# A change to a kernel

A Trainium2 kernel in Tile for eight cores. Each change is traced through the code before it is run; then its result is given, and at the end why.

## The inputs

From the reference program:

~~~python
kernel_name = 'mk_seq_preln_d2_jaxref_r8_9781be'
~~~

The reference program's inputs, by name, type and shape, before any split over the cores:

~~~text
L0_attn_x: bfloat16 [8, 256, 128]
L0_attn_Wqa: bfloat16 [128, 64]
L0_attn_Wqb: bfloat16 [64, 128]
L0_attn_Wkva: bfloat16 [128, 32]
L0_attn_Wkvb: bfloat16 [32, 64]
L0_attn_Wout: bfloat16 [128, 128]
L0_attn_bout: bfloat16 [128]
L0_ffn_W1: bfloat16 [8, 128, 512]
L0_ffn_b1: bfloat16 [8, 512]
L0_ffn_W2: bfloat16 [8, 512, 128]
L0_ffn_b2: bfloat16 [8, 128]
L0_ffn_gate_W: bfloat16 [128, 8]
L0_ffn_shared_W: bfloat16 [128, 128]
L0_ffn_shared_b: bfloat16 [128]
L0_ffn_gamma: bfloat16 [128]
L0_ffn_beta: bfloat16 [128]
L1_attn_norm_w: bfloat16 [128]
L1_attn_Wq: bfloat16 [128, 128]
L1_attn_Wk: bfloat16 [128, 128]
L1_attn_Wv: bfloat16 [128, 128]
L1_attn_Wo: bfloat16 [128, 128]
L1_attn_Wu: bfloat16 [128, 128]
L1_ffn_gate_w: bfloat16 [128, 8]
L1_ffn_gate_b: bfloat16 [8]
L1_ffn_w1: bfloat16 [8, 128, 512]
L1_ffn_b1: bfloat16 [8, 512]
L1_ffn_w2: bfloat16 [8, 512, 128]
L1_ffn_b2: bfloat16 [8, 128]
~~~

## The kernel

This version passes the check below. Parts that the changes do not touch are left out, as marked.

~~~python
import numpy as np
import ml_dtypes
from contextlib import ExitStack
import concourse.bass as bass
import concourse.tile as tile
from concourse import mybir
F32 = mybir.dt.float32
BF = mybir.dt.bfloat16
ALU = mybir.AluOpType
AF = mybir.ActivationFunctionType
AX = mybir.AxisListType
P = 128
def input_shard_spec():
    return {"L0_attn_x": (("core_a", "core_b", "hbm"), None, None)}
def _const_bf():
    i = np.arange(P)
    maskq = np.where(i[None, :] > i[:, None], -30000.0, 0.0)
    same = (i[:, None] // 32) == (i[None, :] // 32)
    cum = (same & (i[:, None] <= i[None, :])).astype(float)
    seg = ((i[:, None] // 32) == np.arange(4)[None, :]) / 32.0
    blk = ((i[:, None] // 8) == np.arange(16)[None, :]).astype(float)
    blk = np.repeat(blk[:, :, None], 9, axis=2).reshape(P, 144)
# ... lines 23 to 50 left out
def kernel(tc, ins, outs):
    nc = tc.nc
    V, S, G, T, SY = nc.vector, nc.scalar, nc.gpsimd, nc.tensor, nc.sync
    ET = mybir.EngineType
# ... lines 55 to 61 left out
    es = ExitStack()
    with tc.tile_pool(name="sb", bufs=1) as sb, tc.tile_pool(name="wk", bufs=2) as wk, es:
        made = {}
        def st(shape, dt, name):
            if name not in made:
                made[name] = sb.tile(shape, dt, name=name)
            return made[name]
# ... lines 69 to 73 left out
        def phase(**tags):
            close_phase()
            ph_["n"] += 1
            ph_["stack"] = ExitStack()
            ph_["ps"] = ph_["stack"].enter_context(
                tc.tile_pool(name=f"ps{ph_['n']}", bufs=1, space=bass.MemoryType.PSUM, reuse_waits="tile"))
            ph_["tags"] = tags
        def bank(name, tag="b", dt=F32):
            return ph_["ps"].tile([P, 512 if dt == F32 else 1024], dt, name=name, tag=tag, bufs=ph_["tags"][tag])
        es.enter_context(tc.manual_schedule(engines={ET.Activation, ET.PE, ET.DVE}))
        es.callback(close_phase)
        phase(b=8)
        x0 = st([P, 2, P], BF, "x0")
# ... lines 87 to 109 left out
        W1, W2, B2 = [], [], []
# ... lines 111 to 116 left out
        nw = st([P, 1], BF, "nw")
# ... lines 118 to 136 left out
        def c_(k):
            a, b = co[k]
            return cb[:, a:b]
# ... lines 140 to 143 left out
        G.affine_select(out=identt[:], in_=onesb[:], pattern=[[-1, P]], compare_op=ALU.is_equal, fill=0.0,
                        base=0, channel_multiplier=1)
        ident = identt[:]
        keep = st([P, P], BF, "keep")
        negj = st([P, P], BF, "negj")
        V.memset(negj[:], -1.0 / P)
        epst = st([P, 2], F32, "epst")
        V.memset(epst[:, 0:1], 1e-5)
        V.memset(epst[:, 1:2], 1e-11)
        eps5, eps11 = epst[:, 0:1], epst[:, 1:2]
        S.preload_act_table_set("natural_log_exp_and_others")
        def stats_a(x, i, name):
            mv = st([P, 2, 2], F32, name + "mv")
            b6 = wk.tile([P, 6], F32, name=f"{name}b6{i}", tag="b6", bufs=4)
            V.bn_stats(out=b6[:], in_=x[:, i, :])
            V.bn_aggr(out=mv[:, i, :], in_=b6[:])
            return mv
        def rsqrt(mv, i, name, scale=1.0, bias=None):
            rs = st([P, 2], F32, name + "rs")
            ln_ = wk.tile([P, 1], F32, name=f"{name}ln{i}", tag="ln_", bufs=4)
            S.activation(out=ln_[:], in_=mv[:, i, 1:2], func=AF.Ln, scale=scale, bias=eps5 if bias is None else bias)
            S.activation(out=rs[:, i:i + 1], in_=ln_[:], func=AF.Exp, scale=-0.5)
            return rs
        def warm(n, tag="b"):
            ph_["w"] = ph_.get("w", 0) + 1
            d = bank(f"warm{ph_['w']}", tag)
            for _ in range(n):
                T.matmul(d[:], lhsT=ident, rhs=W1[0][:, 0, :], start=True, stop=True, skip_group_check=True)
        def transposes(name, srcs, tag="b"):
            pt = bank(name, tag, BF)
            for k, s_ in enumerate(srcs):
                T.transpose(out=pt[:, k * P:(k + 1) * P], in_=s_, identity=ident)
            return pt
# ... lines 177 to 185 left out
        G.affine_select(out=keep[:], in_=onesb[:], pattern=[[1, P]], compare_op=ALU.is_ge, fill=0.0,
                        base=0, channel_multiplier=-1)
        keep64 = st([P, 64], BF, "keep64")
# ... lines 189 to 192 left out
        mv0 = [stats_a(x0, i, "a") for i in range(2)][0]
        S.copy(out=xT[:], in_=pxt[:, 0:256])
# ... lines 195 to 204 left out
        G.tensor_copy(out=qd, in_=q4)
        G.tensor_copy(out=wc[64:96, 128:160].rearrange("p (g d) -> p g d", g=4), in_=k4[:, :, :, 0])
        G.tensor_copy(out=wc[64:96, 320:352].rearrange("p (g d) -> p g d", g=4), in_=k4[:, :, :, 1])
        V.tensor_copy(out=wah[:], in_=pw[:, 0:96])
        V.tensor_copy(out=qsd[:, :, :, 0::2], in_=q4[:, :, :, 1::2])
        V.tensor_tensor(out=wal[:], in0=pw[:, 0:96], in1=wah[:], op=ALU.subtract)
        V.tensor_copy(out=qsd[:, :, :, 1::2], in_=q4[:, :, :, 0::2])
        V.tensor_copy(out=ksd[:, :, 0::2], in_=k4[:, :, 1::2, 0])
        V.tensor_copy(out=ksd[:, :, 1::2], in_=k4[:, :, 0::2, 0])
        pqa = bank("pqa")
        T.matmul(pqa[0:96, 0:256], lhsT=wah[:], rhs=xT[:], start=True, stop=False)
        T.matmul(pqa[0:96, 0:256], lhsT=wal[:], rhs=xT[:], start=False, stop=True)
        for i in range(2):
            rs0 = rsqrt(mv0, i, "a")
        qah = st([96, 256], BF, "qah")
        qal = st([96, 256], BF, "qal")
        V.tensor_copy(out=qah[:], in_=pqa[0:96, 0:256])
        V.tensor_tensor(out=qal[:], in0=pqa[0:96, 0:256], in1=qah[:], op=ALU.subtract)
        cst = st([P, 2, 16], F32, "cst")
        rot = st([P, 2, 2, 160], F32, "rot")
# ... lines 225 to 281 left out
        def attn0(check):
# ... lines 283 to 287 left out
            def scores(u):
                p, g = u
                s2 = bank(f"s{p}{g}", "s")
                r = slice(32 * g, 32 * g + 32)
                if p < 2:
                    T.matmul(s2[:], lhsT=kT[r, 0:P], rhs=qT[r, 2 * p:2 * p + 2, :].rearrange("p j t -> p (j t)"),
                             start=True, stop=True)
                else:
                    T.matmul(s2[:], lhsT=kT[r, P:256], rhs=qT[r, :, P:256], start=True, stop=True)
                pT = pTs[u] = wk.tile([P, 512], BF, name=f"pT{p}{g}", tag="pT", bufs=12)
                S.activation(out=pT[:], in_=s2[:], func=AF.Exp, scale=float(8 ** -0.5))
                if p < 2:
                    v_ = pT[:].rearrange("p (j i t) -> p j i t", j=2, i=2)[:, :, 0, :]
                else:
                    v_ = pT[:].rearrange("p (j t) -> p j t", j=4)
                masks[u] = (v_, 2 if p < 2 else 4)
            def mask(u):
                v_, n = masks[u]
                kp = keep[:].unsqueeze(1).to_broadcast([P, n, P])
                if check:
                    V.tensor_tensor(out=v_, in0=v_, in1=kp, op=ALU.mult)
                else:
                    V.scalar_tensor_tensor(out=v_, in0=v_, scalar=1e30, in1=kp, op0=ALU.min, op1=ALU.mult)
            def values(u):
                p, g = u
                pT = pTs[u]
                first = u == (0, 0)
                for jj in range(2 if p < 2 else 4):
                    h = 4 * g + jj + (2 * p if p < 2 else 0)
                    if p < 2:
                        b = 2 * jj * P
                        T.matmul(o_ps[0][:, h, :], lhsT=pT[:, b:b + P], rhs=vau[:, 0, g, :],
                                 start=first and jj == 0, stop=True, skip_group_check=True)
                        T.matmul(o_ps[1][:, h, :], lhsT=pT[:, b + P:b + 256], rhs=vau[:, 0, g, :],
                                 start=first and jj == 0, stop=False, skip_group_check=True)
                    else:
                        T.matmul(o_ps[1][:, h, :], lhsT=pT[:, jj * P:(jj + 1) * P], rhs=vau[:, 1, g, :],
                                 start=False, stop=True, skip_group_check=True)
# ... lines 326 to 328 left out
            px = [None, None]
            mv = [None]
            def finish(i):
                V.reciprocal(out=rsum[:, i, :], in_=o_ps[i][:, :, 8])
                V.tensor_tensor(out=ob[:, i, :].rearrange("p (h d) -> p h d", d=8), in0=o_ps[i][:, :, 0:8],
                                in1=rsum[:, i, :].unsqueeze(2).to_broadcast([P, 16, 8]), op=ALU.mult)
            def project(i):
                pt = transposes(f"pot{i}", [ob[:, i, :]], "s")
                (V.tensor_copy if i else S.copy)(out=oT[:, i, :], in_=pt[:, 0:P])
                px[i] = bank(f"px{i}", "s")
                T.matmul(px[i][:, 0:P], lhsT=oT[:, i, :], rhs=wout[:], start=True, stop=True)
            def residual(i):
                V.tensor_tensor(out=x1[:, i, :], in0=px[i][:, 0:P], in1=xp[:, i, :], op=ALU.add)
            U = units
            for k in range(6):
                scores(U[k])
            for k in range(0, 12, 2):
                mask(U[k])
                if k == 8:
                    finish(0)
                mask(U[k + 1])
                values(U[k])
                values(U[k + 1])
                if k + 6 < 12:
                    scores(U[k + 6])
                    scores(U[k + 7])
                if k == 8:
                    project(0)
            residual(0)
            mv = stats_a(x1, 0, "f0")
            finish(1)
            project(1)
            return mv, residual
        def sums_ok():
            rsum = made["rsum"]
            ok = st([P, 2, 32], F32, "ok")
            rs_ = rsum[:].rearrange("p i h -> p (i h)")
            V.tensor_scalar(out=ok[:, 0], in0=rs_, scalar1=1e-30, scalar2=None, op0=ALU.is_gt)
            V.scalar_tensor_tensor(out=ok[:, 1], in0=rs_, scalar=1e30, in1=ok[:, 0], op0=ALU.is_lt, op1=ALU.mult)
            okb = st([P, 1], BF, "okb")
            V.tensor_reduce(out=okb[:], in_=ok[:, 1], axis=AX.X, op=ALU.min)
            return okb
# ... lines 371 to 395 left out
        def ffn_front(l, x, gate_w, mv, residual, fill, after_gate):
# ... lines 397 to 401 left out
            rs = st([P, 2], F32, f"f{l}rs")
            def evict(dst, pt, i):
                if l == 0:
                    V.tensor_copy(out=dst[:, i * P:(i + 1) * P], in_=pt[:, 0:P])
                else:
                    V.tensor_copy(out=dst[:].rearrange("p (q m) -> p q m", q=2)[:, :, 64 * i:64 * i + 64],
                                  in_=pt[:, 0:P].rearrange("p (m q) -> p q m", q=2))
            def norm(i):
                m_, r_ = mv[:, i, 0:1], rs[:, i:i + 1]
                V.tensor_scalar(out=hh[:, i, :], in0=x[:, i, :], scalar1=m_, scalar2=r_, op0=ALU.subtract, op1=ALU.mult)
                G.tensor_scalar(out=hf[:, i, :], in0=x[:, i, :], scalar1=m_, scalar2=r_, op0=ALU.subtract, op1=ALU.mult)
                G.tensor_tensor(out=hl[:, i, :], in0=hf[:, i, :], in1=hh[:, i, :], op=ALU.subtract)
            rsqrt(mv, 0, f"f{l}")
            norm(0)
            residual(1)
            phase(y=2, h=5, m=1)
            stats_a(x, 1, f"f{l}")
            rsqrt(mv, 1, f"f{l}")
            if l == 0:
                S.preload_act_table_set("gelu_and_others")
            evict(hT, transposes(f"ph{l}0", [hh[:, 0, :]], "y"), 0)
            norm(1)
            fill()
            evict(hT, transposes(f"ph{l}1", [hh[:, 1, :]], "y"), 1)
            early = [ffn_w1(l, hT, 0)]
            for i in range(2):
                evict(hlT, transposes(f"pl{l}{i}", [hl[:, i, :]], "y"), i)
            top = st([P, 2, 8], F32, f"top{l}")
            lgs = st([P, 2, 8], F32, f"lgs{l}")
# ... lines 431 to 445 left out
        def ffn_w1(l, hT, e, mid=None):
            hs = [wk.tile([P, 2, 256], BF, name=f"hE{l}{e}{a}", tag="hE", bufs=8) for a in range(2)]
            pHs = [None, None]
            def mm(a):
                pHs[a] = bank(f"pH{l}{e}{a}", "h")
                for k in range(2):
                    c = 2 * a + k
                    T.matmul(pHs[a][:, k * 256:(k + 1) * 256], lhsT=W1[l][:, e, c * P:(c + 1) * P], rhs=hT[:], start=True, stop=True)
            def act(a):
                for k in range(2):
                    b = b1T[:, l, 4 * e + 2 * a + k:4 * e + 2 * a + k + 1]
                    o = pHs[a][:, k * 256:(k + 1) * 256]
                    if l == 0 or a == 0 or e < 3:
                        S.activation(out=hs[a][:, k, :], in_=o, func=AF.Gelu if l == 0 else AF.Relu, bias=b)
                    else:
                        V.tensor_scalar(out=hs[a][:, k, :], in0=o, scalar1=b, scalar2=0.0, op0=ALU.add, op1=ALU.max)
            mm(0)
            mm(1)
            act(0)
            if mid is not None:
                mid()
            act(1)
            return hs
        def ffn_w2(l, e, hs, comb, acc, dst):
            for i in range(2):
                py = bank(f"py{l}{e}{i}", "y")
                for c in range(4):
                    T.matmul(py[:, 0:P], lhsT=hs[c // 2][:, c % 2, i * P:(i + 1) * P], rhs=W2[l][:, e, c, :],
                             start=(c == 0), stop=(c == 3))
                V.scalar_tensor_tensor(out=dst[:, i, :], in0=py[:, 0:P], scalar=comb[:, i, e:e + 1],
                                       in1=acc[:, i, :], op0=ALU.mult, op1=ALU.add)
        def ffn_experts(l, hT, early, comb, first, acc, dst, hooks):
            hs = list(early)
            for e in range(8):
                ffn_w2(l, e, hs[e], comb, first if e == 0 else acc, dst if e == 7 else acc)
                if len(hs) < 8:
                    hs.append(ffn_w1(l, hT, len(hs)))
                for h in hooks.get(e, ()):
                    h()
        def b2_hooks(l, comb, acc):
            cbf = st([P, 2, 8], BF, f"cbf{l}")
            cT = st([8, 256], BF, f"cT{l}")
            t = {}
            def a():
                V.tensor_copy(out=cbf[:], in_=comb[:])
# ... lines 491 to 493 left out
                    T.transpose(out=t["p"][0:8, i * P:(i + 1) * P], in_=cbf[:, i, :], identity=ident)
            def c():
                V.tensor_copy(out=cT[:], in_=t["p"][0:8, 0:256])
                t["b"] = bank(f"pb{l}", "m")
                for i in range(2):
                    T.matmul(t["b"][:, i * P:(i + 1) * P], lhsT=cT[:, i * P:(i + 1) * P], rhs=B2[l][:], start=True, stop=True)
            def d():
                V.tensor_tensor(out=acc[:], in0=acc[:], in1=t["b"][:, 0:256].rearrange("p (i d) -> p i d", i=2), op=ALU.add)
            return {0: [a], 1: [b], 2: [c], 3: [d]}
        def ffn0(mv, residual, first):
            def fill():
                if first:
                    pb1 = bank("pb1", "h", BF)
                    for l in range(2):
                        T.transpose(out=pb1[:, l * 32:(l + 1) * 32], in_=b1s[:, l, :], identity=ident[0:32, 0:32])
                    S.copy(out=b1T[:].rearrange("p l c -> p (l c)"), in_=pb1[:, 0:64])
                warm(3, "h")
# ... lines 511 to 543 left out
            if first:
                t = {}
                def sums():
                    t["ok"] = sums_ok()
                def count():
                    t["pf"] = count_ok(t["ok"])
                def store():
                    V.tensor_copy(out=flag[:], in_=t["pf"][0:1, 0:1])
                def lw_t():
                    t["lw"] = transposes("plw", [lw[:, k, :] for k in range(5)], "m")
                def lw_out():
                    V.tensor_copy(out=lwT[:].rearrange("p k d -> p (k d)"), in_=t["lw"][:, 0:640])
                    V.tensor_copy(out=nwf[:], in_=nw[:])
                for k, f in [(0, sums), (3, count), (4, store), (4, lw_t), (5, lw_out)]:
                    hooks.setdefault(k, []).append(f)
            ffn_experts(0, hT, early, comb, shh, acc, acc, hooks)
            S.preload_act_table_set("natural_log_exp_and_others")
            x2 = st([P, 2, P], F32, "x2")
            mv = [stats_a(acc, i, "o") for i in range(2)][0]
            for i in range(2):
                rs = rsqrt(mv, i, "o")
            def scaled(i):
                V.scalar_tensor_tensor(out=x2[:, i], in0=acc[:, i], scalar=mv[:, i, 0:1], in1=gb[:, 0, :],
                                       op0=ALU.subtract, op1=ALU.mult)
            def added(i):
                V.scalar_tensor_tensor(out=x2[:, i], in0=x2[:, i], scalar=rs[:, i:i + 1], in1=x1b[:, i],
                                       op0=ALU.mult, op1=ALU.add)
            return x2, scaled, added
        lwT = st([P, 5, P], BF, "lwT")
        nwf = st([P, 1], F32, "nwf")
        def attn1(x2, scaled, added):
# ... lines 575 to 581 left out
            added(0)
            scaled(1)
            mv = stats_a(x2, 0, "c")
            added(1)
            stats_a(x2, 1, "c")
            for i in range(2):
                rx = rsqrt(mv, i, "cx", 1.0 + 1e-6, eps11)
            for i in range(2):
                rz = rsqrt(mv, i, "c")
            pts = []
            for i in range(2):
                V.tensor_scalar(out=xn[:, i], in0=x2[:, i], scalar1=mv[:, i, 0:1], scalar2=rx[:, i:i + 1],
                                op0=ALU.subtract, op1=ALU.mult)
                pts.append(transposes(f"pxn{i}", [xn[:, i]], "a"))
            for i in range(2):
                V.tensor_scalar(out=xnT[:, i], in0=pts[i][:, 0:P], scalar1=nwf[:, 0:1], scalar2=None, op0=ALU.mult)
            for i in range(2):
                V.tensor_scalar(out=zb[:, i], in0=x2[:, i], scalar1=mv[:, i, 0:1], scalar2=rz[:, i:i + 1],
                                op0=ALU.subtract, op1=ALU.mult)
                G.tensor_scalar(out=z[:, i], in0=x2[:, i], scalar1=mv[:, i, 0:1], scalar2=rz[:, i:i + 1],
                                op0=ALU.subtract, op1=ALU.mult)
            pqk = st([P, 2, 256], BF, "pqk")
            va2 = st([P, 2, 16, 9], BF, "va2")
            G.memset(va2[:], 1.0)
            pps, exs = [], []
            for i in range(2):
                pp = bank(f"pp{i}", "a")
                pps.append(pp)
                T.matmul(pp[:, 0:384], lhsT=xnT[:, i], rhs=lwT[:, 0:3].rearrange("p k d -> p (k d)"), start=True, stop=True)
                ex = wk.tile([P, 256], F32, name=f"ex{i}", tag="ex")
                exs.append(ex)
                S.activation(out=ex[:], in_=pp[:, 0:256], func=AF.Exp)
            for i in range(2):
                S.copy(out=va2[:, i, :, 0:8], in_=pps[i][:, 256:384].rearrange("p (h d) -> p h d", d=8))
            pzt = transposes("pzt", [zb[:, 0], zb[:, 1]], "b")
            pm = bank("pm", "l")
            for i in range(2):
                T.matmul(pm[:, 4 * i:4 * i + 4], lhsT=zb[:, i], rhs=c_("seg"), start=True, stop=True)
                T.matmul(pm[:, 128 + i * P:128 + (i + 1) * P], lhsT=c_("cum"), rhs=zb[:, i], start=True, stop=True)
            S.copy(out=zT[:].rearrange("p i t -> p (i t)"), in_=pzt[:, 0:256])
            mst = st([P, 8], BF, "mst")
            for i in range(2):
                V.tensor_scalar(out=exs[i][:], in0=exs[i][:], scalar1=1.0, scalar2=None, op0=ALU.min)
                V.scalar_tensor_tensor(out=pqk[:, i], in0=pps[i][:, 0:256], scalar=0.0, in1=exs[i][:], op0=ALU.max, op1=ALU.add)
                if i == 0:
                    V.tensor_copy(out=mst[:], in_=pm[:, 0:8])
            qTf = st([P, 2, P], BF, "qTf")
            kTf = st([P, 2, P], BF, "kTf")
            qm = st([P, 2, 4, P], BF, "qm")
            hmv = c_("hm").rearrange("p (j t) -> p j t", j=4)
            vflat = [va2[:, i].rearrange("p h d -> p (h d)") for i in range(2)]
            sbr = st([P, 7, 144], BF, "sbr")
            sbk = st([P, 7, 144], BF, "sbk")
            def qk_transposes(i):
                ptq = transposes(f"ptq{i}", [pqk[:, i, 0:P]], "b")
                ptk = transposes(f"ptk{i}", [pqk[:, i, P:256]], "b")
                V.tensor_tensor(out=qm[:, i], in0=ptq[:, 0:P].unsqueeze(1).to_broadcast([P, 4, P]), in1=hmv, op=ALU.mult)
                S.copy(out=kTf[:, i], in_=ptk[:, 0:P])
                S.copy(out=qTf[:, i], in_=ptq[:, 0:P])
            def states(q):
                pst = bank(f"pst{q}", "b")
                nn = 3 if q < 2 else 1
                for n in range(3 * q, 3 * q + nn):
                    o = pst[:, (n % 3) * 144:(n % 3) * 144 + 144]
                    if n < 4:
                        m = 32 * (n + 1)
                        T.matmul(o, lhsT=pqk[0:m, 0, 128:256], rhs=vflat[0][0:m], start=True, stop=True)
                    else:
                        m = 32 * (n - 3)
                        T.matmul(o, lhsT=pqk[:, 0, 128:256], rhs=vflat[0], start=True, stop=False)
                        T.matmul(o, lhsT=pqk[0:m, 1, 128:256], rhs=vflat[1][0:m], start=False, stop=True)
                S.copy(out=sbr[:, 3 * q:3 * q + nn, :].rearrange("p n c -> p (n c)"), in_=pst[:, 0:nn * 144])
            def states_out(q):
                nn = 3 if q < 2 else 1
                V.tensor_tensor(out=sbk[:, 3 * q:3 * q + nn, :], in0=sbr[:, 3 * q:3 * q + nn, :],
                                in1=c_("blk").unsqueeze(1).to_broadcast([P, nn, 144]), op=ALU.mult)
            aT = [wk.tile([P, 2, 4, 64], BF, name=f"aT{g}", tag="aT", bufs=4) for g in range(4)]
            pas = {}
            def lin_scores():
                for g in range(4):
                    pas[g] = bank(f"pa{g}", "a")
                for i in range(2):
                    for h in range(2):
                        t = slice(64 * h, 64 * h + 64)
                        for g in range(4):
                            r = slice(32 * g, 32 * g + 32)
                            T.matmul(pas[g][t, i * 256:i * 256 + 256].rearrange("p (j t) -> p j t", j=4),
                                     lhsT=kTf[r, i, t], rhs=qm[r, i, :, t], start=True, stop=True,
                                     skip_group_check=True)
            def lin_mask(g, direct):
                k64 = keep64[:].unsqueeze(1).to_broadcast([P, 8, 64])
                dst = aT[g][:].rearrange("p i j t -> p (i j) t")
                src = pas[g][:].rearrange("p (x t) -> p x t", t=64)
                if not direct:
                    S.copy(out=dst, in_=src)
                    src = dst
                V.tensor_tensor(out=dst, in0=src, in1=k64, op=ALU.mult)
            qk_transposes(0)
            states(0)
            qk_transposes(1)
            lin_scores()
            pu = bank("pu", "b")
            for i in range(2):
                T.matmul(pu[:, i * P:(i + 1) * P], lhsT=zT[:, i], rhs=lwT[:, 4], start=True, stop=True)
            T.matmul(pu[:, 256:264], lhsT=lw[:, 4, :], rhs=mst[:], start=True, stop=True)
            wst = st([P, 8], BF, "wst")
            ub = st([P, 2, P], F32, "ub")
            V.tensor_copy(out=wst[:], in_=pu[:, 256:264])
            S.copy(out=ub[:].rearrange("p i d -> p (i d)"), in_=pu[:, 0:256])
            states(1)
            lin_mask(0, True)
            L = st([P, 2, 9], F32, "L")
            scr = st([P, 2, P], F32, "scr")
            pl = bank("plg", "b")
# ... lines 696 to 700 left out
            V.scalar_tensor_tensor(out=L[:, :, 0:8], in0=pl[:, 0:16].rearrange("p (i n) -> p i n", i=2),
                                   scalar=float(128 ** -0.5), in1=cf[:, 32:50].rearrange("p (i n) -> p i n", i=2)[:, :, 0:8],
                                   op0=ALU.mult, op1=ALU.add)
            lm = st([P, 2], F32, "lm")
            V.tensor_reduce(out=lm[:], in_=L[:], axis=AX.X, op=ALU.max)
            V.tensor_tensor(out=L[:], in0=L[:], in1=lm[:].unsqueeze(2).to_broadcast([P, 2, 9]), op=ALU.subtract)
            S.activation(out=L[:], in_=L[:], func=AF.Exp)
            lin_mask(1, False)
            states(2)
            states_out(0)
            V.tensor_reduce(out=lm[:], in_=L[:], axis=AX.X, op=ALU.add)
            rec = st([P, 2], F32, "rec")
            V.reciprocal(out=rec[:], in_=lm[:])
            gbf = st([P, 2, 8], BF, "gbf")
            V.tensor_tensor(out=gbf[:], in0=L[:, :, 0:8], in1=rec[:].unsqueeze(2).to_broadcast([P, 2, 8]), op=ALU.mult)
            gcur = st([P, 2], F32, "gcur")
            V.tensor_tensor(out=gcur[:], in0=L[:, :, 8], in1=rec[:], op=ALU.mult)
            xg = st([P, 2, P], F32, "xg")
            for i in range(2):
                G.tensor_scalar(out=z[:, i], in0=z[:, i], scalar1=gcur[:, i:i + 1], scalar2=None, op0=ALU.mult)
                G.tensor_tensor(out=xg[:, i], in0=z[:, i], in1=x2[:, i], op=ALU.add)
            gT = st([8, 256], BF, "gT")
            ao = st([P, 2, P], BF, "ao")
# ... lines 724 to 726 left out
            def lin_values(i):
                pn[i] = bank(f"pn{i}", "b")
                num = pn[i][:, 0:144]
                for h in range(2):
                    t = slice(64 * h, 64 * h + 64)
                    inter = 2 * (2 * i + h) - 1
                    if inter > 0:
                        T.matmul(num[t, :], lhsT=qTf[:, i, t], rhs=sbk[:, inter, :], start=True, stop=False,
                                 skip_group_check=True)
                    for g in range(4):
                        for j in range(4):
                            c = 4 * g + j
                            T.matmul(num[t, 9 * c:9 * c + 9], lhsT=aT[g][t, i, j, :], rhs=va2[t, i, c, :],
                                     start=(inter < 0), stop=True, skip_group_check=True)
            def lin_out(i):
                nv = pn[i][:, 0:144].rearrange("p (h d) -> p h d", d=9)
                V.tensor_scalar(out=den[:, i], in0=nv[:, :, 8], scalar1=1e-6, scalar2=None, op0=ALU.add)
                V.reciprocal(out=den[:, i], in_=den[:, i])
                V.tensor_tensor(out=ao[:, i].rearrange("p (h d) -> p h d", d=8), in0=nv[:, :, 0:8],
                                in1=den[:, i].unsqueeze(2).to_broadcast([P, 16, 8]), op=ALU.mult)
            def ao_out(i):
                pt = transposes(f"pat{i}", [ao[:, i]], "b")
                S.copy(out=aoT[:, i], in_=pt[:, 0:P])
            pgt = bank("pgt", "b", BF)
            for i in range(2):
                T.transpose(out=pgt[0:8, i * P:(i + 1) * P], in_=gbf[:, i, :], identity=ident)
            lin_mask(2, True)
            V.tensor_copy(out=gT[:], in_=pgt[0:8, 0:256])
            lin_mask(3, False)
            lin_values(0)
            pgs = st([P, 10, P], BF, "pgs")
            pg_sb = st([P, 10, P], BF, "pg_sb")
            order = [(0, n) for n in range(3)] + [(1, n) for n in range(7)]
            def gate_rows(i, a, b):
                pG = bank(f"pG{a}", "a")
                for k in range(a, b):
                    n = order[k][1]
                    T.matmul(pG[:, (k - a) * P:(k - a + 1) * P], lhsT=sel[:, n * P:(n + 1) * P],
                             rhs=gT[:, i * P:(i + 1) * P], start=True, stop=True)
                S.copy(out=pgs[:, a:b, :].rearrange("p n t -> p (n t)"), in_=pG[:, 0:(b - a) * P])
                return i, a, b
            def gated(i, a, b):
                V.tensor_tensor(out=pg_sb[:, a:b, :], in0=pgs[:, a:b, :],
                                in1=qTf[:, i].unsqueeze(1).to_broadcast([P, b - a, P]), op=ALU.mult)
            states_out(1)
            r0_ = gate_rows(0, 0, 3)
            r1_ = gate_rows(1, 3, 7)
            r2_ = gate_rows(1, 7, 10)
            lin_values(1)
            states_out(2)
            lin_out(0)
            gated(*r0_)
            gated(*r1_)
            lin_out(1)
            gated(*r2_)
            ao_out(0)
            x3 = st([P, 2, P], F32, "x3")
            t3 = st([P, 2, P], F32, "t3")
            pxo = [bank(f"pxo{i}", "a") for i in range(2)]
            def project(i, a, b):
                o = pxo[i][:, 0:P]
                for k in range(a, b):
                    n = order[k][1]
                    T.matmul(o, lhsT=pg_sb[:, k, :],
                             rhs=sbk[:, n, :].rearrange("p (h d) -> p h d", d=9)[:, :, 0:8], start=(k == a), stop=(k == b - 1))
            def attend(i):
                T.matmul(pxo[i][:, P:256], lhsT=aoT[:, i], rhs=lwT[:, 3], start=True, stop=True)
            def residual(i):
                V.tensor_tensor(out=t3[:, i], in0=pxo[i][:, 0:P], in1=xg[:, i], op=ALU.add)
                V.scalar_tensor_tensor(out=x3[:, i], in0=pxo[i][:, P:256], scalar=gcur[:, i:i + 1], in1=t3[:, i],
                                       op0=ALU.mult, op1=ALU.add)
            project(0, 0, 3)
            attend(0)
            ao_out(1)
            residual(0)
            mv3 = stats_a(x3, 0, "f1")
            project(1, 3, 10)
            attend(1)
            return x3, mv3, residual
        mine = st([P, 2, P], BF, "mine")
        def ffn1(x3, mv, residual):
            x3b = st([P, 2, P], BF, "x3b")
            acc = st([P, 2, P], F32, "acc1")
# ... lines 810 to 814 left out
            def fill():
                G.tensor_copy(out=x3b[:], in_=x3[:])
                warm(3, "h")
# ... lines 818 to 842 left out
~~~

## The check

Each version is built for the chip and then run in the instruction-level simulator with its race detector on. The run must end, and the outputs must be finite and agree with the reference within bounds. A version can fail by a data race, a semaphore race, a deadlock, NaN or inf, wrong values, a read of memory that it has not written, or a refusal by the build. The simulator fills memory that was never written with NaN and refuses most reads of bytes that still belong to an earlier tile. Tile gives a tile its slot at its first write; tiles of one tag take their slots in the order in which the code first writes them, while other ready work may be reordered; a deadlock over slots is found when the kernel is built. The race detector takes semaphore waits and drains, with what follows from them, as order. Queue order serves between TensorE's matmuls and transposes, except in the row-tile case below; on another engine it does not order a compute instruction's write after an earlier compute instruction's read, whatever the distance. It also counts as data races, when nothing orders them, two engines on one PSUM bank and 32-partition quadrant, reads included; two matmuls from different row tiles of one tiling mode into one bank and quadrant; and two Pool instructions in which different Q7 cores both read or both write the same 16 partitions, the cores being counted from each operand's start partition. A wait on an engine's compute instruction covers its earlier compute instructions. Most reads of SBUF or PSUM bytes last written under another tensor's name are refused, padding included.

## Change 1, to the kernel above

~~~diff
--- before.py
+++ after.py
@@ -80,7 +80,7 @@
             ph_["tags"] = tags
         def bank(name, tag="b", dt=F32):
             return ph_["ps"].tile([P, 512 if dt == F32 else 1024], dt, name=name, tag=tag, bufs=ph_["tags"][tag])
-        es.enter_context(tc.manual_schedule(engines={ET.Activation, ET.PE, ET.DVE}))
+        es.enter_context(tc.manual_schedule(engines={ET.Activation, ET.PE, ET.DVE, ET.Pool}))
         es.callback(close_phase)
         phase(b=8)
         x0 = st([P, 2, P], BF, "x0")
@@ -147,10 +147,8 @@
         keep = st([P, P], BF, "keep")
         negj = st([P, P], BF, "negj")
         V.memset(negj[:], -1.0 / P)
-        epst = st([P, 2], F32, "epst")
-        V.memset(epst[:, 0:1], 1e-5)
-        V.memset(epst[:, 1:2], 1e-11)
-        eps5, eps11 = epst[:, 0:1], epst[:, 1:2]
+        nhalf = st([P, 2], F32, "nhalf")
+        V.memset(nhalf[:], -0.5)
         S.preload_act_table_set("natural_log_exp_and_others")
         def stats_a(x, i, name):
             mv = st([P, 2, 2], F32, name + "mv")
@@ -158,12 +156,13 @@
             V.bn_stats(out=b6[:], in_=x[:, i, :])
             V.bn_aggr(out=mv[:, i, :], in_=b6[:])
             return mv
-        def rsqrt(mv, i, name, scale=1.0, bias=None):
+        def rsqrt(mv, i, name, eps=1e-5):
             rs = st([P, 2], F32, name + "rs")
-            ln_ = wk.tile([P, 1], F32, name=f"{name}ln{i}", tag="ln_", bufs=4)
-            S.activation(out=ln_[:], in_=mv[:, i, 1:2], func=AF.Ln, scale=scale, bias=eps5 if bias is None else bias)
-            S.activation(out=rs[:, i:i + 1], in_=ln_[:], func=AF.Exp, scale=-0.5)
+            ve = st([P, 2], F32, name + "ve")
+            G.tensor_scalar(out=ve[:, i], in0=mv[:, i, 1], scalar1=eps, scalar2=None, op0=ALU.add)
+            G.tensor_tensor(out=rs[:, i], in0=ve[:, i], in1=nhalf[:, i], op=ALU.pow)
             return rs
+        ONE = [slice(0, 1), slice(1, 2)]
         def warm(n, tag="b"):
             ph_["w"] = ph_.get("w", 0) + 1
             d = bank(f"warm{ph_['w']}", tag)
@@ -214,8 +213,7 @@
         pqa = bank("pqa")
         T.matmul(pqa[0:96, 0:256], lhsT=wah[:], rhs=xT[:], start=True, stop=False)
         T.matmul(pqa[0:96, 0:256], lhsT=wal[:], rhs=xT[:], start=False, stop=True)
-        for i in range(2):
-            rs0 = rsqrt(mv0, i, "a")
+        rs0 = rsqrt(mv0, slice(0, 2), "a")
         qah = st([96, 256], BF, "qah")
         qal = st([96, 256], BF, "qal")
         V.tensor_copy(out=qah[:], in_=pqa[0:96, 0:256])
@@ -329,12 +327,12 @@
             px = [None, None]
             mv = [None]
             def finish(i):
-                V.reciprocal(out=rsum[:, i, :], in_=o_ps[i][:, :, 8])
                 V.tensor_tensor(out=ob[:, i, :].rearrange("p (h d) -> p h d", d=8), in0=o_ps[i][:, :, 0:8],
                                 in1=rsum[:, i, :].unsqueeze(2).to_broadcast([P, 16, 8]), op=ALU.mult)
-            def project(i):
+            def turn(i):
                 pt = transposes(f"pot{i}", [ob[:, i, :]], "s")
                 (V.tensor_copy if i else S.copy)(out=oT[:, i, :], in_=pt[:, 0:P])
+            def project(i):
                 px[i] = bank(f"px{i}", "s")
                 T.matmul(px[i][:, 0:P], lhsT=oT[:, i, :], rhs=wout[:], start=True, stop=True)
             def residual(i):
@@ -345,6 +343,7 @@
             for k in range(0, 12, 2):
                 mask(U[k])
                 if k == 8:
+                    V.reciprocal(out=rsum[:, 0, :], in_=o_ps[0][:, :, 8])
                     finish(0)
                 mask(U[k + 1])
                 values(U[k])
@@ -353,10 +352,14 @@
                     scores(U[k + 6])
                     scores(U[k + 7])
                 if k == 8:
-                    project(0)
+                    turn(0)
+            S.preload_act_table_set("gelu_and_others")
+            project(0)
+            V.reciprocal(out=rsum[:, 1, :], in_=o_ps[1][:, :, 8])
             residual(0)
+            finish(1)
             mv = stats_a(x1, 0, "f0")
-            finish(1)
+            turn(1)
             project(1)
             return mv, residual
         def sums_ok():
@@ -407,22 +410,29 @@
                     V.tensor_copy(out=dst[:].rearrange("p (q m) -> p q m", q=2)[:, :, 64 * i:64 * i + 64],
                                   in_=pt[:, 0:P].rearrange("p (m q) -> p q m", q=2))
             def norm(i):
-                m_, r_ = mv[:, i, 0:1], rs[:, i:i + 1]
-                V.tensor_scalar(out=hh[:, i, :], in0=x[:, i, :], scalar1=m_, scalar2=r_, op0=ALU.subtract, op1=ALU.mult)
-                G.tensor_scalar(out=hf[:, i, :], in0=x[:, i, :], scalar1=m_, scalar2=r_, op0=ALU.subtract, op1=ALU.mult)
+                V.tensor_scalar(out=hh[:, i, :], in0=x[:, i, :], scalar1=mv[:, i, 0:1], scalar2=rs[:, i:i + 1],
+                                op0=ALU.subtract, op1=ALU.mult)
+            def norm_low(i):
+                G.tensor_scalar(out=hf[:, i, :], in0=x[:, i, :], scalar1=mv[:, i, 0:1], scalar2=rs[:, i:i + 1],
+                                op0=ALU.subtract, op1=ALU.mult)
                 G.tensor_tensor(out=hl[:, i, :], in0=hf[:, i, :], in1=hh[:, i, :], op=ALU.subtract)
-            rsqrt(mv, 0, f"f{l}")
-            norm(0)
-            residual(1)
+            rsqrt(mv, ONE[0], f"f{l}")
+            if l == 0:
+                norm(0)
+                residual(1)
             phase(y=2, h=5, m=1)
+            pt = transposes(f"ph{l}0", [hh[:, 0, :]], "y") if l == 0 else None
             stats_a(x, 1, f"f{l}")
-            rsqrt(mv, 1, f"f{l}")
-            if l == 0:
-                S.preload_act_table_set("gelu_and_others")
-            evict(hT, transposes(f"ph{l}0", [hh[:, 0, :]], "y"), 0)
+            rsqrt(mv, ONE[1], f"f{l}")
+            if l == 1:
+                norm(0)
+                pt = transposes(f"ph{l}0", [hh[:, 0, :]], "y")
             norm(1)
+            evict(hT, pt, 0)
             fill()
             evict(hT, transposes(f"ph{l}1", [hh[:, 1, :]], "y"), 1)
+            for i in range(2):
+                norm_low(i)
             early = [ffn_w1(l, hT, 0)]
             for i in range(2):
                 evict(hlT, transposes(f"pl{l}{i}", [hl[:, i, :]], "y"), i)
@@ -467,21 +477,27 @@
             act(1)
             return hs
         def ffn_w2(l, e, hs, comb, acc, dst):
-            for i in range(2):
-                py = bank(f"py{l}{e}{i}", "y")
-                for c in range(4):
-                    T.matmul(py[:, 0:P], lhsT=hs[c // 2][:, c % 2, i * P:(i + 1) * P], rhs=W2[l][:, e, c, :],
+            py = [bank(f"py{l}{e}{i}", "y") for i in range(2)]
+            runs = [(0, 3), (1, 3), (0, 4), (1, 4)] if e == 7 else [(0, 4), (1, 4)]
+            done = [0, 0]
+            for i, n in runs:
+                for c in range(done[i], n):
+                    T.matmul(py[i][:, 0:P], lhsT=hs[c // 2][:, c % 2, i * P:(i + 1) * P], rhs=W2[l][:, e, c, :],
                              start=(c == 0), stop=(c == 3))
-                V.scalar_tensor_tensor(out=dst[:, i, :], in0=py[:, 0:P], scalar=comb[:, i, e:e + 1],
+                done[i] = n
+            for i in range(2):
+                V.scalar_tensor_tensor(out=dst[:, i, :], in0=py[i][:, 0:P], scalar=comb[:, i, e:e + 1],
                                        in1=acc[:, i, :], op0=ALU.mult, op1=ALU.add)
         def ffn_experts(l, hT, early, comb, first, acc, dst, hooks):
             hs = list(early)
             for e in range(8):
+                for h in hooks.get(("v", e), ()):
+                    h()
                 ffn_w2(l, e, hs[e], comb, first if e == 0 else acc, dst if e == 7 else acc)
+                for h in hooks.get(("p", e), ()):
+                    h()
                 if len(hs) < 8:
                     hs.append(ffn_w1(l, hT, len(hs)))
-                for h in hooks.get(e, ()):
-                    h()
         def b2_hooks(l, comb, acc):
             cbf = st([P, 2, 8], BF, f"cbf{l}")
             cT = st([8, 256], BF, f"cT{l}")
@@ -494,12 +510,13 @@
                     T.transpose(out=t["p"][0:8, i * P:(i + 1) * P], in_=cbf[:, i, :], identity=ident)
             def c():
                 V.tensor_copy(out=cT[:], in_=t["p"][0:8, 0:256])
+            def d():
                 t["b"] = bank(f"pb{l}", "m")
                 for i in range(2):
                     T.matmul(t["b"][:, i * P:(i + 1) * P], lhsT=cT[:, i * P:(i + 1) * P], rhs=B2[l][:], start=True, stop=True)
-            def d():
+            def f():
                 V.tensor_tensor(out=acc[:], in0=acc[:], in1=t["b"][:, 0:256].rearrange("p (i d) -> p i d", i=2), op=ALU.add)
-            return {0: [a], 1: [b], 2: [c], 3: [d]}
+            return {("v", 0): [a], ("p", 0): [b], ("v", 1): [c], ("p", 1): [d], ("v", 2): [f]}
         def ffn0(mv, residual, first):
             def fill():
                 if first:
@@ -553,15 +570,15 @@
                     t["lw"] = transposes("plw", [lw[:, k, :] for k in range(5)], "m")
                 def lw_out():
                     V.tensor_copy(out=lwT[:].rearrange("p k d -> p (k d)"), in_=t["lw"][:, 0:640])
-                    V.tensor_copy(out=nwf[:], in_=nw[:])
-                for k, f in [(0, sums), (3, count), (4, store), (4, lw_t), (5, lw_out)]:
+                    V.tensor_scalar(out=nwf[:], in0=nw[:], scalar1=(1.0 + 1e-6) ** -0.5, scalar2=None, op0=ALU.mult)
+                for k, f in [(("v", 2), sums), (("p", 2), count), (("v", 3), store), (("p", 3), lw_t), (("v", 4), lw_out)]:
                     hooks.setdefault(k, []).append(f)
             ffn_experts(0, hT, early, comb, shh, acc, acc, hooks)
             S.preload_act_table_set("natural_log_exp_and_others")
             x2 = st([P, 2, P], F32, "x2")
-            mv = [stats_a(acc, i, "o") for i in range(2)][0]
-            for i in range(2):
-                rs = rsqrt(mv, i, "o")
+            for i in range(2):
+                mv = stats_a(acc, i, "o")
+                rs = rsqrt(mv, ONE[i], "o")
             def scaled(i):
                 V.scalar_tensor_tensor(out=x2[:, i], in0=acc[:, i], scalar=mv[:, i, 0:1], in1=gb[:, 0, :],
                                        op0=ALU.subtract, op1=ALU.mult)
@@ -582,12 +599,11 @@
             added(0)
             scaled(1)
             mv = stats_a(x2, 0, "c")
+            rx = rsqrt(mv, ONE[0], "cx", 1e-11 / (1.0 + 1e-6))
             added(1)
             stats_a(x2, 1, "c")
-            for i in range(2):
-                rx = rsqrt(mv, i, "cx", 1.0 + 1e-6, eps11)
-            for i in range(2):
-                rz = rsqrt(mv, i, "c")
+            rsqrt(mv, ONE[1], "cx", 1e-11 / (1.0 + 1e-6))
+            rz = rsqrt(mv, slice(0, 2), "c")
             pts = []
             for i in range(2):
                 V.tensor_scalar(out=xn[:, i], in0=x2[:, i], scalar1=mv[:, i, 0:1], scalar2=rx[:, i:i + 1],
@@ -603,16 +619,15 @@
             pqk = st([P, 2, 256], BF, "pqk")
             va2 = st([P, 2, 16, 9], BF, "va2")
             G.memset(va2[:], 1.0)
-            pps, exs = [], []
+            pps, exs, rls = [], [], []
             for i in range(2):
                 pp = bank(f"pp{i}", "a")
                 pps.append(pp)
                 T.matmul(pp[:, 0:384], lhsT=xnT[:, i], rhs=lwT[:, 0:3].rearrange("p k d -> p (k d)"), start=True, stop=True)
-                ex = wk.tile([P, 256], F32, name=f"ex{i}", tag="ex")
-                exs.append(ex)
-                S.activation(out=ex[:], in_=pp[:, 0:256], func=AF.Exp)
-            for i in range(2):
-                S.copy(out=va2[:, i, :, 0:8], in_=pps[i][:, 256:384].rearrange("p (h d) -> p h d", d=8))
+                exs.append(wk.tile([P, 256], F32, name=f"ex{i}", tag="ex"))
+                rls.append(wk.tile([P, 256], F32, name=f"rl{i}", tag="rl"))
+                S.activation(out=exs[i][:], in_=pp[:, 0:256], func=AF.Exp)
+                S.activation(out=rls[i][:], in_=pp[:, 0:256], func=AF.Relu)
             pzt = transposes("pzt", [zb[:, 0], zb[:, 1]], "b")
             pm = bank("pm", "l")
             for i in range(2):
@@ -620,11 +635,8 @@
                 T.matmul(pm[:, 128 + i * P:128 + (i + 1) * P], lhsT=c_("cum"), rhs=zb[:, i], start=True, stop=True)
             S.copy(out=zT[:].rearrange("p i t -> p (i t)"), in_=pzt[:, 0:256])
             mst = st([P, 8], BF, "mst")
-            for i in range(2):
-                V.tensor_scalar(out=exs[i][:], in0=exs[i][:], scalar1=1.0, scalar2=None, op0=ALU.min)
-                V.scalar_tensor_tensor(out=pqk[:, i], in0=pps[i][:, 0:256], scalar=0.0, in1=exs[i][:], op0=ALU.max, op1=ALU.add)
-                if i == 0:
-                    V.tensor_copy(out=mst[:], in_=pm[:, 0:8])
+            def feature(i):
+                V.scalar_tensor_tensor(out=pqk[:, i], in0=exs[i][:], scalar=1.0, in1=rls[i][:], op0=ALU.min, op1=ALU.add)
             qTf = st([P, 2, P], BF, "qTf")
             kTf = st([P, 2, P], BF, "kTf")
             qm = st([P, 2, 4, P], BF, "qm")
@@ -632,12 +644,6 @@
             vflat = [va2[:, i].rearrange("p h d -> p (h d)") for i in range(2)]
             sbr = st([P, 7, 144], BF, "sbr")
             sbk = st([P, 7, 144], BF, "sbk")
-            def qk_transposes(i):
-                ptq = transposes(f"ptq{i}", [pqk[:, i, 0:P]], "b")
-                ptk = transposes(f"ptk{i}", [pqk[:, i, P:256]], "b")
-                V.tensor_tensor(out=qm[:, i], in0=ptq[:, 0:P].unsqueeze(1).to_broadcast([P, 4, P]), in1=hmv, op=ALU.mult)
-                S.copy(out=kTf[:, i], in_=ptk[:, 0:P])
-                S.copy(out=qTf[:, i], in_=ptq[:, 0:P])
             def states(q):
                 pst = bank(f"pst{q}", "b")
                 nn = 3 if q < 2 else 1
@@ -668,28 +674,43 @@
                             T.matmul(pas[g][t, i * 256:i * 256 + 256].rearrange("p (j t) -> p j t", j=4),
                                      lhsT=kTf[r, i, t], rhs=qm[r, i, :, t], start=True, stop=True,
                                      skip_group_check=True)
-            def lin_mask(g, direct):
-                k64 = keep64[:].unsqueeze(1).to_broadcast([P, 8, 64])
+            k64 = keep64[:].unsqueeze(1).to_broadcast([P, 8, 64])
+            def lin_evict(g):
+                S.copy(out=aT[g][:].rearrange("p i j t -> p (i j) t"), in_=pas[g][:].rearrange("p (x t) -> p x t", t=64))
+            def lin_mask(E, g, direct):
                 dst = aT[g][:].rearrange("p i j t -> p (i j) t")
-                src = pas[g][:].rearrange("p (x t) -> p x t", t=64)
-                if not direct:
-                    S.copy(out=dst, in_=src)
-                    src = dst
-                V.tensor_tensor(out=dst, in0=src, in1=k64, op=ALU.mult)
+                src = pas[g][:].rearrange("p (x t) -> p x t", t=64) if direct else dst
+                E.tensor_tensor(out=dst, in0=src, in1=k64, op=ALU.mult)
+            feature(0)
+            ptq, ptk = [None, None], [None, None]
+            def qk_transposes(i):
+                ptq[i] = transposes(f"ptq{i}", [pqk[:, i, 0:P]], "b")
+                ptk[i] = transposes(f"ptk{i}", [pqk[:, i, P:256]], "b")
+            def q_mask(i):
+                V.tensor_tensor(out=qm[:, i], in0=ptq[i][:, 0:P].unsqueeze(1).to_broadcast([P, 4, P]), in1=hmv, op=ALU.mult)
+            def k_out(i):
+                S.copy(out=kTf[:, i], in_=ptk[i][:, 0:P])
             qk_transposes(0)
-            states(0)
-            qk_transposes(1)
-            lin_scores()
+            V.tensor_copy(out=mst[:], in_=pm[:, 0:8])
+            feature(1)
+            k_out(0)
+            S.copy(out=qTf[:, 0], in_=ptq[0][:, 0:P])
             pu = bank("pu", "b")
             for i in range(2):
                 T.matmul(pu[:, i * P:(i + 1) * P], lhsT=zT[:, i], rhs=lwT[:, 4], start=True, stop=True)
             T.matmul(pu[:, 256:264], lhsT=lw[:, 4, :], rhs=mst[:], start=True, stop=True)
+            q_mask(0)
+            qk_transposes(1)
+            k_out(1)
             wst = st([P, 8], BF, "wst")
             ub = st([P, 2, P], F32, "ub")
             V.tensor_copy(out=wst[:], in_=pu[:, 256:264])
+            q_mask(1)
+            lin_scores()
             S.copy(out=ub[:].rearrange("p i d -> p (i d)"), in_=pu[:, 0:256])
-            states(1)
-            lin_mask(0, True)
+            for i in range(2):
+                S.copy(out=va2[:, i, :, 0:8], in_=pps[i][:, 256:384].rearrange("p (h d) -> p h d", d=8))
+            S.copy(out=qTf[:, 1], in_=ptq[1][:, 0:P])
             L = st([P, 2, 9], F32, "L")
             scr = st([P, 2, P], F32, "scr")
             pl = bank("plg", "b")
@@ -704,10 +725,14 @@
             lm = st([P, 2], F32, "lm")
             V.tensor_reduce(out=lm[:], in_=L[:], axis=AX.X, op=ALU.max)
             V.tensor_tensor(out=L[:], in0=L[:], in1=lm[:].unsqueeze(2).to_broadcast([P, 2, 9]), op=ALU.subtract)
+            lin_evict(3)
             S.activation(out=L[:], in_=L[:], func=AF.Exp)
-            lin_mask(1, False)
-            states(2)
-            states_out(0)
+            lin_mask(G, 3, False)
+            lin_mask(V, 0, True)
+            lin_evict(1)
+            states(0)
+            states(1)
+            lin_evict(2)
             V.tensor_reduce(out=lm[:], in_=L[:], axis=AX.X, op=ALU.add)
             rec = st([P, 2], F32, "rec")
             V.reciprocal(out=rec[:], in_=lm[:])
@@ -715,6 +740,8 @@
             V.tensor_tensor(out=gbf[:], in0=L[:, :, 0:8], in1=rec[:].unsqueeze(2).to_broadcast([P, 2, 8]), op=ALU.mult)
             gcur = st([P, 2], F32, "gcur")
             V.tensor_tensor(out=gcur[:], in0=L[:, :, 8], in1=rec[:], op=ALU.mult)
+            lin_mask(V, 1, False)
+            lin_mask(V, 2, False)
             xg = st([P, 2, P], F32, "xg")
             for i in range(2):
                 G.tensor_scalar(out=z[:, i], in0=z[:, i], scalar1=gcur[:, i:i + 1], scalar2=None, op0=ALU.mult)
@@ -727,21 +754,23 @@
             def lin_values(i):
                 pn[i] = bank(f"pn{i}", "b")
                 num = pn[i][:, 0:144]
+                for c in range(16):
+                    for h in range(2):
+                        t = slice(64 * h, 64 * h + 64)
+                        T.matmul(num[t, 9 * c:9 * c + 9], lhsT=aT[c // 4][t, i, c % 4, :], rhs=va2[t, i, c, :],
+                                 start=(c == 0), stop=False, skip_group_check=True)
                 for h in range(2):
                     t = slice(64 * h, 64 * h + 64)
                     inter = 2 * (2 * i + h) - 1
                     if inter > 0:
-                        T.matmul(num[t, :], lhsT=qTf[:, i, t], rhs=sbk[:, inter, :], start=True, stop=False,
+                        T.matmul(num[t, :], lhsT=qTf[:, i, t], rhs=sbk[:, inter, :], start=False, stop=True,
                                  skip_group_check=True)
-                    for g in range(4):
-                        for j in range(4):
-                            c = 4 * g + j
-                            T.matmul(num[t, 9 * c:9 * c + 9], lhsT=aT[g][t, i, j, :], rhs=va2[t, i, c, :],
-                                     start=(inter < 0), stop=True, skip_group_check=True)
-            def lin_out(i):
+            def lin_den(i):
                 nv = pn[i][:, 0:144].rearrange("p (h d) -> p h d", d=9)
                 V.tensor_scalar(out=den[:, i], in0=nv[:, :, 8], scalar1=1e-6, scalar2=None, op0=ALU.add)
                 V.reciprocal(out=den[:, i], in_=den[:, i])
+            def lin_out(i):
+                nv = pn[i][:, 0:144].rearrange("p (h d) -> p h d", d=9)
                 V.tensor_tensor(out=ao[:, i].rearrange("p (h d) -> p h d", d=8), in0=nv[:, :, 0:8],
                                 in1=den[:, i].unsqueeze(2).to_broadcast([P, 16, 8]), op=ALU.mult)
             def ao_out(i):
@@ -750,9 +779,9 @@
             pgt = bank("pgt", "b", BF)
             for i in range(2):
                 T.transpose(out=pgt[0:8, i * P:(i + 1) * P], in_=gbf[:, i, :], identity=ident)
-            lin_mask(2, True)
+            states_out(0)
             V.tensor_copy(out=gT[:], in_=pgt[0:8, 0:256])
-            lin_mask(3, False)
+            states_out(1)
             lin_values(0)
             pgs = st([P, 10, P], BF, "pgs")
             pg_sb = st([P, 10, P], BF, "pg_sb")
@@ -768,40 +797,46 @@
             def gated(i, a, b):
                 V.tensor_tensor(out=pg_sb[:, a:b, :], in0=pgs[:, a:b, :],
                                 in1=qTf[:, i].unsqueeze(1).to_broadcast([P, b - a, P]), op=ALU.mult)
-            states_out(1)
             r0_ = gate_rows(0, 0, 3)
+            states(2)
+            lin_values(1)
             r1_ = gate_rows(1, 3, 7)
             r2_ = gate_rows(1, 7, 10)
-            lin_values(1)
+            gated(*r0_)
+            lin_den(0)
             states_out(2)
             lin_out(0)
-            gated(*r0_)
             gated(*r1_)
+            lin_den(1)
+            gated(*r2_)
             lin_out(1)
-            gated(*r2_)
-            ao_out(0)
             x3 = st([P, 2, P], F32, "x3")
             t3 = st([P, 2, P], F32, "t3")
-            pxo = [bank(f"pxo{i}", "a") for i in range(2)]
+            pxr = [None, None]
+            pxa = [None, None]
             def project(i, a, b):
-                o = pxo[i][:, 0:P]
+                pxr[i] = bank(f"pxr{i}", "a")
                 for k in range(a, b):
                     n = order[k][1]
-                    T.matmul(o, lhsT=pg_sb[:, k, :],
+                    T.matmul(pxr[i][:, 0:P], lhsT=pg_sb[:, k, :],
                              rhs=sbk[:, n, :].rearrange("p (h d) -> p h d", d=9)[:, :, 0:8], start=(k == a), stop=(k == b - 1))
             def attend(i):
-                T.matmul(pxo[i][:, P:256], lhsT=aoT[:, i], rhs=lwT[:, 3], start=True, stop=True)
+                pxa[i] = bank(f"pxa{i}", "a")
+                T.matmul(pxa[i][:, 0:P], lhsT=aoT[:, i], rhs=lwT[:, 3], start=True, stop=True)
             def residual(i):
-                V.tensor_tensor(out=t3[:, i], in0=pxo[i][:, 0:P], in1=xg[:, i], op=ALU.add)
-                V.scalar_tensor_tensor(out=x3[:, i], in0=pxo[i][:, P:256], scalar=gcur[:, i:i + 1], in1=t3[:, i],
+                V.scalar_tensor_tensor(out=x3[:, i], in0=pxa[i][:, 0:P], scalar=gcur[:, i:i + 1], in1=t3[:, i],
                                        op0=ALU.mult, op1=ALU.add)
             project(0, 0, 3)
+            ao_out(0)
+            project(1, 3, 10)
+            ao_out(1)
             attend(0)
-            ao_out(1)
+            attend(1)
+            for i in range(2):
+                V.tensor_tensor(out=t3[:, i], in0=pxr[i][:, 0:P], in1=xg[:, i], op=ALU.add)
             residual(0)
+            residual(1)
             mv3 = stats_a(x3, 0, "f1")
-            project(1, 3, 10)
-            attend(1)
             return x3, mv3, residual
         mine = st([P, 2, P], BF, "mine")
         def ffn1(x3, mv, residual):
~~~

### Trace

1. Hunks in order.
- `manual_schedule` gains `ET.Pool`.
- `epst` goes; `nhalf` [P,2] F32 comes.
- `rsqrt` moves from ScalarE Ln/Exp to two Pool ops through `ve`; `i` becomes a slice.
- `rs0` is made in one call.
- attn0: `finish` and `project` are split (`turn`), the reciprocals move, and the gelu table preload moves here (tag "s").
- ffn_front: `norm`/`norm_low` split, reordered around `phase`, tag "y".
- `ffn_w2` holds both `py` banks; hook keys become ("v",e)/("p",e); `b2_hooks` is restaged (tag "m").
- `nwf` is scaled; the "o" and "c" norms are reordered.
- attn1: `rls` (tag "rl"), `feature`, reordered copies, `lin_mask(E,…)`, new `lin_values` flags, `pxr`/`pxa` replace `pxo`, both residuals run inside.

2. New `rsqrt` operands. With `slice(0,2)`, `mv[:, i, 1]` is [P,2], as are `ve[:, i]`, `nhalf[:, i]` and `rs[:, i]`; with `ONE[0]` all are [P,1]. All lie in SBUF, so the ban on GpSimd in PSUM is not touched. `nhalf` is written whole by `V.memset(nhalf[:], -0.5)` before any call. The names (`ave`, `f0ve`, `ove`, `cxve`, `cve`, `f1ve`) are distinct. The Trainium skill does not say whether Pool takes `pow` elementwise; this stays as residual risk.

3. Is the "cx" value preserved? Old: ((1+1e-6)v+1e-11)^-0.5. New: (v+1e-11/(1+1e-6))^-0.5, with `nwf` multiplied by `(1.0 + 1e-6) ** -0.5`. The product agrees, because `nwf` multiplies `xnT`, made from `xn`, which alone uses `rx`. `rz` keeps 1e-5.

4. Pool in code order. Every printed Pool op reads values produced earlier in the code: `rsqrt` after `stats_a`, `norm_low` after `norm`, `lin_mask(G, 3, False)` after `lin_evict(3)`, `z`/`xg` after `gcur`. No forward wait appears there.

5. attn0, tag "s". Trip k=8: reciprocal, `finish(0)`, mask, values, then `turn(0)` transposes `ob[:,0]`. Trip k=10 finishes the values. Then `project(0)` reads `oT[:,0]`, copied by S inside `turn(0)`; `rsum[:,1]` is written before `finish(1)`, and `finish(1)` before `turn(1)`. The gelu preload follows the last printed score Exp (k+6=11 is issued at trip k=4), so no printed Exp runs under the wrong set here. `residual(1)` still precedes `phase` for l=0.

6. For l=1, `residual(1)` is skipped. Is `x3[:,1]` unwritten? attn1 now runs `residual(0)` and `residual(1)` before returning, so `stats_a(x, 1, …)` reads written bytes. `phase` then closes the old banks with their readers already in the code.

7. ffn_front banks, y=2: `ph0` is written before `norm(1)`, evicted by `evict(hT, pt, 0)`, then `ph1`, `pl0`, `pl1` in turn. At most two are live. `hl` is made by `norm_low` before the `pl` transposes.

8. `ffn_w2`. e=0: py0 c=0..3, py1 c=0..3, then two V reads. e=7: runs (0,3),(1,3),(0,4),(1,4); `done` gives c=0,1,2 to each and then c=3. Start falls only on c=0, and the groups sit in two banks, so neither `first_mm` clears the other's bits. The next expert's py waits on V reads that wait on nothing later.

9. Tag "m", one slot: the cbf transposes (p0), read by `c` (v1); `pb` written by `d` (p1), read by `f` (v2); `count` (p2), read by `store` (v3); `plw` (p3), read by `lw_out` (v4). Each read precedes the next first write. `f` adds to `acc` after e=1's update and before e=2's: the sum is the same. Whether hidden lines of ffn0 or ffn1 set integer hook keys is not shown; no verdict rests on it.

10. attn1, tag "a". The phase line is left out; four `pas` are live at once, so a is at least 4. Slots: pxn0, pxn1, pp0, pp1, then pas0..3. pas2 needs pp0 freed, but its last reader `S.copy(out=va2…)` now stands after `lin_scores()`. Does PE wait on ScalarE while ScalarE waits on PE? ScalarE order: Exp/Relu for both, zT, kTf0, qTf0, kTf1, ub, va2 twice, qTf1. Those wait on ptk1 and pu, both ahead of `lin_scores` on PE. No cycle, since S reaches the va2 copies without any `pas`.

11. Tag "b": pzt, ptq0, ptk0, pu, ptq1, ptk1, plg, pst0, pst1, pgt, pn0, pst2, pn1, pat0, pat1. With three slots (a=4, b=3, l=1 fills eight banks): pu takes pzt's after the zT copy; ptq1 takes ptk0's after `k_out(0)`; ptk1 takes ptq0's after `q_mask(0)` and qTf0; plg takes ptk1's after `k_out(1)`. The pst tiles follow pu and ptq1, freed by wst and ub, and by `q_mask(1)` and qTf1. pgt takes plg's after the L op. pn0 takes pst0's, pst2 pst1's, pn1 pgt's after the gT copy. pat0 takes pst2's after its S copy. All drain. With only two slots, `k_out(1)` would need ptk1, which needs pu's `ub` copy behind it on S: a cycle. That count is unseen, and two is not shown.

12. `feature`: min(exp,1)+relu equals the old min(exp,1)+max(pp,0). `exs` and `rls` are both SBUF and have two slots each. `mst` reads `pm` after its matmuls and precedes pu's third matmul.

13. `lin_values` flags. For i=0, h=0: c=0 has start, clearing the bits of quadrants 0-1; c=1..15 write disjoint 9-column runs with bits clear and so overwrite, as the Trainium skill states for a matmul without `first_mm`. h=1 uses quadrants 2-3, so the alternation cannot clear h=0's bits. Then `inter` = 1 (i=0,h=1), 3 and 5 (i=1) add over columns 0:144, all 16×9 set. i=0,h=0 never gets stop=True, but `last_mm` has no effect and `skip_group_check=True` is given. Row tiles 0 and 64 never share a quadrant; the K=128 matmul is another tiling mode.

14. Order of sources: `sbk` 0-2 by `states_out(0)`, 3-5 by `states_out(1)`, both before `lin_values(0)`; 6 by `states_out(2)` before `project(1,3,10)`. The states matmuls read `va2` after its copies. `aT` masks 0, 1, 2 (V) and 3 (G) all precede `lin_values`. pas1..3 are evicted by S before the SBUF masks; the Pool mask reads `dst`, not PSUM.

15. Tail, tag "a": pG0, pG3, pG7, pxr0, pxr1, pxa0, pxa1. The pG slots free on the `pgs` copies; the last four are live together within four slots. `t3` is written for both i before either `residual`. `aoT` is copied before each `attend`.

16. Weighing: no printed line yields a cycle, a lost sum or an unwritten read. The riskiest new access is `lin_scores` writing pp0's and pp1's banks ahead of the va2 copies in code; the S order in step 10 closes it. Remaining doubt lies in Pool `pow`, the unseen phase counts and the hooks. The forecast is a pass.

Verdict before the run: it passes the check (chance of passing: 73 in 100).

### Result

The version passed the check.

## Why change 1 passed

A near version deadlocked:

~~~text
concourse.bass_interp.DeadlockException: Deadlock detected!
Tile ptk1_819 (needed by I-820, InstMatmult from kernel.py::174) is waiting for a slot of tag 'b' of pool 'ps4' (bufs=3); all of that tag's slots are held by ptq0_805, ptq1_817, pu_812.
If the tiles on a line above must be live at the same time, raise bufs= for their tag or give some of them another tag.
Core 0, ins I-821, InstTensorCopy from kernel.py::692 deadlocked waiting for instruction I-820, InstMatmult from kernel.py::174 to complete in instruction I-821
Core 0, ins I-830, InstMatmult from kernel.py::674 deadlocked waiting for instruction I-820, InstMatmult from kernel.py::174 to start in instruction I-830
[cut]
~~~

From that version to this one:

~~~diff
--- before.py
+++ after.py
@@ -695,4 +695,5 @@
             feature(1)
             k_out(0)
+            S.copy(out=qTf[:, 0], in_=ptq[0][:, 0:P])
             pu = bank("pu", "b")
             for i in range(2):
@@ -710,6 +711,5 @@
             for i in range(2):
                 S.copy(out=va2[:, i, :, 0:8], in_=pps[i][:, 256:384].rearrange("p (h d) -> p h d", d=8))
-            for i in range(2):
-                S.copy(out=qTf[:, i], in_=ptq[i][:, 0:P])
+            S.copy(out=qTf[:, 1], in_=ptq[1][:, 0:P])
             L = st([P, 2, 9], F32, "L")
             scr = st([P, 2, P], F32, "scr")
~~~

The place most likely to break is tag `b` of attn1. The message gives `bufs=3`, and tiles of one tag are first written in code order: pzt, ptq0, ptk0, pu, ptq1, ptk1. `Activation` is scheduled manually, so its copies run in code order.

pu takes pzt's slot, freed by the zT copy. `k_out(0)` frees ptk0's slot. ptk1 then needs one more, and `S.copy(out=qTf[:, 0], in_=ptq[0][:, 0:P])`, placed before pu, supplies it: with `q_mask(0)` on VectorE, every reader of ptq0 stands before ptk1 is needed.

The near version copied both `qTf` halves after the `va2` copies, hence behind `k_out(1)` on ScalarE. Its message lists the holders of all three slots: ptq0, ptq1, pu. ptq0 waits for its qTf copy, pu for the `ub` copy, ptq1 for its own qTf copy; all stand behind `k_out(1)`. That copy reads ptk1, which has no slot. I-821 waiting for I-820 is this pair: `S.copy(out=kTf[:, i], in_=ptk[i][:, 0:P])` behind the transpose into ptk1.

The rule, from the code and the message: a slot is freed only after its tile's last reader, so, where no other slot of the tag can come free, no such reader may stand on its manually scheduled engine behind an instruction that waits for the tile that needs the slot. Found while building, nothing reaches a chip.

The trace in hindsight. The forecast was right. Step 11 decided it: it frees ptq0's slot "after `q_mask(0)` and qTf0" and lets every tag `b` tile drain. It assumed three slots because the phase line is left out; the message confirms `bufs=3`.

Step 5 is false in one number: "k+6=11 is issued at trip k=4". At k=4, k+6 is 10; U[11] is issued by `scores(U[k + 7])`. Its conclusion stands.

Step 16 named `lin_scores` writing pp0's and pp1's banks ahead of the `va2` copies as the riskiest access; the near version broke at ptk1 instead.

The pass settles the doubts about Pool `pow`, the hidden phase counts and the hidden hook keys for the build and the simulator only. Steps 9, 10 and 11 rested on left-out lines.

To carry over. When copies out of tiles of one tag are reordered on a manually scheduled engine, list the holders of every slot at each new first write, and check that some holder's last reader stands ahead of any instruction on its engine that waits for the new tile.
